# A change to a kernel

A Trainium2 kernel in raw Bass. Each change is traced through the code before it is run; then its result is given, and at the end why.

## The inputs

The reference program's inputs, by name, type and shape:

~~~text
x: float32 [4096, 256]
adj: bool [4096, 4096]
L0_gnn_masked_x: float32 [4096, 256]
L0_gnn_Wlq: float32 [256, 256]
L0_gnn_Wlk: float32 [256, 256]
L0_gnn_Wlv: float32 [256, 256]
L0_gnn_blv: float32 [256]
L0_gnn_Wgq: float32 [256, 256]
L0_gnn_Wgk: float32 [256, 256]
L0_gnn_Wgv: float32 [256, 256]
L0_gnn_bgv: float32 [256]
L0_gnn_Wes: float32 [256, 1]
L0_gnn_Wev: float32 [256, 256]
L0_gnn_bev: float32 [256]
L0_ffn_ln_g: float32 [256]
L0_ffn_ln_b: float32 [256]
L0_ffn_attn_w: float32 [256, 256]
L0_ffn_attn_b: float32 [256]
L0_ffn_gate_w: float32 [8, 256]
L0_ffn_fc1_w: float32 [8, 1024, 256]
L0_ffn_fc1_b: float32 [8, 1024]
L0_ffn_fc2_w: float32 [8, 256, 1024]
L0_ffn_fc2_b: float32 [8, 256]
L0_ffn_next_w: float32 [256, 256]
L0_ffn_next_b: float32 [256]
~~~

## The kernel

This version passes the check below. Parts that the changes do not touch are left out, as marked.

~~~python
import concourse.bass as bass
from concourse import mybir
from contextlib import ExitStack
fp32 = mybir.dt.float32
fp32r = mybir.dt.float32r
uint8 = mybir.dt.uint8
ALU = mybir.AluOpType
ACT = mybir.ActivationFunctionType
AX = mybir.AxisListType
N, D, E, HID = 4096, 256, 8, 1024
P = 128
KD = D // P
NT = N // P
CH = 512
TG = CH // P
NG = N // CH
# ... lines 17 to 31 left out
def wait(engine, semaphore, value):
    if isinstance(value, int) and value <= 0:
        return
    engine.wait_ge(semaphore, value)
# ... lines 36 to 42 left out
def gnn_moe_kernel(nc, x, mx, mxT, adj, wlqT, wlkT, wgkT, wgqT, wgv, bgv, wes, wlv, blv, wev, bev,
# ... lines 44 to 46 left out
    v_dram = scratch("v_scratch", (NT, P, 2 * D))
# ... lines 48 to 55 left out
    with ctx:
# ... lines 57 to 74 left out
        def sem(name):
            return ctx.enter_context(nc.semaphore(name))
        settled = {}
        def settle(engine):
            if engine.engine not in settled:
                settled[engine.engine] = sem(f"settled_{len(settled)}")
            engine.sem_inc(settled[engine.engine], 1)
# ... lines 82 to 90 left out
        lnT_lo = sb("lnT_lo", [P, KD, N], fp32r)
        slots_at = nc.sbuf_base
        SLOT = CH * 4
        rings_at = slots_at + SLOTS * SLOT
        scores = nc.alloc_sbuf_tensor_at("scores", [P, SLOTS, CH], fp32, offset=slots_at)
        rings = region(rings_at, nc.sbuf_usable_end)
        p_hi = rings("p_hi", [P, 3, CH], fp32r)
        p_all = rings("p_all", [P, 2, CH])
        p_lo = rings("p_lo", [P, 2, CH], fp32r)
        uT_at = rings_at + 7 * SLOT
        uT = rings("uT", [P, KD, CH])
        uT_low = nc.alloc_sbuf_tensor_at("uT_low", [P, KD, CH], fp32r, offset=uT_at)
        uT_high = rings("uT_high", [P, KD, CH], fp32r)
        top_keys = rings("top_keys", [P, CH])
        top_spread = rings("top_spread", [P, TG, P])
        early_end = rings_at + 7 * SLOT + 2 * 2 * SLOT + 2 * SLOT
        q_at = early_end
        q_raw = rings("q_raw", [P, 2, KD, CH])
        q_lo = nc.alloc_sbuf_tensor_at("q_lo", [P, 2, KD, CH], fp32r, offset=q_at)
        q_hi = rings("q_hi", [P, 2, KD, CH], fp32r)
        v_in = rings("v_in", [P, VRING, 2, 2 * D], fp32r)
        adj8 = rings("adj8", [P, 2, 4 * CH], uint8)
        bias = rings("bias", [P, 2, CH])
        mxt = rings("mxt", [P, D])
        dotted = rings("dotted", [P, 2, D])
        extras = rings("extras", [P, 2, 2, TG])
        extra_top = rings("extra_top", [P, 2, TG])
        top = rings("top", [P, 2, TG])
        extra_gap = rings("extra_gap", [P, 2, TG])
        extra_exp = rings("extra_exp", [P, 2, 2, TG])
        coefs = rings("coefs", [P, 6, TG])
        den, extra_sum, local_top = coefs[:, 3], coefs[:, 4], coefs[:, 5]
        TAIL = SLOTS - 9
        tail = region(slots_at + TAIL * SLOT, rings_at)
        w_all = nc.alloc_sbuf_tensor_at("w_all", [P, 4, KD, D], fp32, offset=slots_at + TAIL * SLOT)
        w_low = tail("w_low", [P, 4, KD, D], fp32r)
        w_high = tail("w_high", [P, 4, KD, D], fp32r)
        gv_b = tail("gv_b", [P, D])
        attc_b = tail("attc_b", [P, D])
        a = region(slots_at, slots_at + TAIL * SLOT)
        xg = a("xg", [P, 2, TG, D])
        lnf = a("lnf", [P, 2, TG, D])
        mg_raw_at = slots_at + 2 * 2 * TG * D * 4
        mg_lo = a("mg_lo", [P, 2, KD, CH], fp32r)
        mg_raw = nc.alloc_sbuf_tensor_at("mg_raw", [P, 2, KD, CH], fp32, offset=mg_raw_at)
        mg_hi = a("mg_hi", [P, 2, KD, CH], fp32r)
        wq_in = a("wq_in", [P, 2, KD, D])
        wgv_in = a("wgv_in", [P, KD, D])
        qw = a("qw", [P, KD, D])
        qw_hi = a("qw_hi", [P, KD, D], fp32r)
        qw_lo = a("qw_lo", [P, KD, D], fp32r)
        q_out = a("q_out", [P, KD, CH])
        st6 = a("st6", [P, TG, 6])
        mv = a("mv", [P, 2, TG, 2])
        veps = a("veps", [P, TG])
        mhalf = a("mhalf", [P, TG])
        rstd = a("rstd", [P, 2, TG])
        lng = a("lng", [P, KD])
        lnb = a("lnb", [P, KD])
        xsum = a("xsum", [P, KD, NG])
        xtotal = a("xtotal", [P, KD])
        xbar_c = a("xbar_c", [P, KD, P])
        lnb_c = a("lnb_c", [P, KD, P])
        ones = a("ones", [P, P])
        share = a("share", [P, P])
        blv_row = a("blv_row", [1, D])
        wlv0_b = a("wlv0_b", [P, D])
        a2 = region(rings_at, early_end)
        vst = a2("vst", [P, 2, TG, 2 * D], fp32r)
        pa = ExitStack()
        tr_ps = [ps(pa, f"tr_ps{k}") for k in range(KD)]
        q_ps = [ps(pa, f"q_ps{k}") for k in range(KD)]
        qw_ps = ps(pa, "qw_ps")
        gw_ps = ps(pa, "gw_ps")
        row_ps = ps(pa, "row_ps")
        attc_ps = ps(pa, "attc_ps")
        x_in = [sem(f"x_in{i}") for i in range(2)]
        mg_in = [sem(f"mg_in{i}") for i in range(2)]
        wq_loaded, wg_loaded, w_loaded, rows_loaded, wlv_loaded = (
            sem(n) for n in ("wq_loaded", "wg_loaded", "w_loaded", "rows_loaded", "wlv_loaded"))
        ident_ready, consts_ready, ones_ready = sem("ident_ready"), sem("consts_ready"), sem("ones_ready")
        stats_done, mv_ready, veps_ready, rstd_ready, ln_ready = (
            sem(n) for n in ("stats_done", "mv_ready", "veps_ready", "rstd_ready", "ln_ready"))
        vhi_ready, vlo_ready, v_stored, tr_done, thi_ready, tlo_ready = (
            sem(n) for n in ("vhi_ready", "vlo_ready", "v_stored", "tr_done", "thi_ready", "tlo_ready"))
        mhi_ready, mlo_ready, mlo_0_ready, q_done, q_copied, q_stored = (
            sem(n) for n in ("mhi_ready", "mlo_ready", "mlo_0_ready", "q_done", "q_copied", "q_stored"))
        qw_done, qw_ready, qwhi_ready, qwlo_ready, gw_done, gw_ready = (
            sem(n) for n in ("qw_done", "qw_ready", "qwhi_ready", "qwlo_ready", "gw_done", "gw_ready"))
        xtotal_ready, xbar_ready, xbar_added, xbar_fixed, lnb_ready, rows_done, attc_done, attg_ready = (
            sem(n) for n in ("xtotal_ready", "xbar_ready", "xbar_added", "xbar_fixed", "lnb_ready", "rows_done",
                             "attc_done", "attg_ready"))
        wlv_ready, whi_ready, wlo_ready, w_stored, row_ready, rows_stored = (
            sem(n) for n in ("wlv_ready", "whi_ready", "wlo_ready", "w_stored", "row_ready", "rows_stored"))
        q_loaded = [sem(f"q_loaded{i}") for i in range(2)]
        adj_in = [sem(f"adj_in{i}") for i in range(2)]
        v_loaded = [sem(f"v_loaded{i}") for i in range(VRING)]
        mx_loaded, qhi_ready, qlo_ready = sem("mx_loaded"), sem("qhi_ready"), sem("qlo_ready")
        def load_queries(sp, n):
            sp.dma_start(q_raw[:, n % 2], q_dram[n]).then_inc(q_loaded[n % 2], 16)
        def load_adjacency(sp, g):
            sp.dma_start(adj8[:, g % 2], adj[g // (KT // 4), g % (KT // 4)]).then_inc(adj_in[g % 2], 16)
        def load_values(sp, i):
            sp.dma_start(v_in[:, i % VRING].bitcast(fp32),
                         v_dram[2 * i % KT:2 * i % KT + 2].rearrange("t p c -> p t c")).then_inc(v_loaded[i % VRING], 16)
        def load_masked_rows(sp, n, j):
            row = j // 2 * (N // 2) + n * RUN + j % 2 * P
            sp.dma_start(mxt[:, :], mx[row:row + P]).then_inc(mx_loaded, 16)
        def groups(eng, group):
            for g in range(2):
                group(g, g % 2)
            with eng.Fori(1, NG // 2 - 1) as h:
                for pp in range(2):
                    group(2 * h + pp, pp, h=h)
            for g in range(NG - 2, NG):
                group(g, g % 2)
        def is_group(g, *which):
            return isinstance(g, int) and g in which
        with nc.Block() as block:
            @block.sync
            def _(sp):
                def load_x(g, pp):
                    sp.dma_start(xg[:, pp], x[bass.ds(g * CH, CH)].rearrange("(t p) d -> p t d", p=P)).then_inc(x_in[pp], 16)
                def load_masked(g, pp):
                    for m in range(2):
                        sp.dma_start(mg_raw[:, pp, :, m * RUN:(m + 1) * RUN],
                                     mxT[:, bass.ds(m * (N // 2) + g * RUN, RUN)].rearrange("(k p) q -> p k q", p=P)).then_inc(mg_in[pp], 16)
                load_x(0, 0)
                for n, w in enumerate((wlqT, wlkT)):
                    sp.dma_start(wq_in[:, n], kblocks(w)).then_inc(wq_loaded, 16)
                load_masked(0, 0)
                load_x(1, 1)
                load_masked(1, 1)
                sp.dma_start(lng[:, :], ln_g).then_inc(rows_loaded, 16)
                sp.dma_start(lnb[:, :], ln_b).then_inc(rows_loaded, 16)
                for n, w in enumerate((wlv, wev, attn_wT, next_wT)):
                    sp.dma_start(w_all[:, n], kblocks(w)).then_inc(w_loaded, 16)
                sp.dma_start(wlv0_b[:, :], wlv[0].partition_broadcast(P)).then_inc(wlv_loaded, 16)
                sp.dma_start(blv_row[:, :], blv[None, :]).then_inc(wlv_loaded, 16)
                def group(g, pp, h=None):
                    if not is_group(g, NG - 2, NG - 1):
                        sp.wait_ge(ln_ready, g + 1)
                        settle(sp)
                        load_x(g + 2, pp)
                    if is_group(g, 0):
                        sp.wait_ge(qw_done, 1)
                        for n, w in enumerate((wgkT, wgqT)):
                            sp.dma_start(wq_in[:, n], kblocks(w)).then_inc(wg_loaded, 16)
                    if not is_group(g, NG - 2, NG - 1):
                        sp.wait_ge(q_done, 2 * g + 2)
                        settle(sp)
                        load_masked(g + 2, pp)
                    if is_group(g, NG - 2):
                        sp.dma_start(wgv_in[:, :, :], kblocks(wgv)).then_inc(wg_loaded, 16)
                        for dst, row in ((gv_b, bgv), (attc_b, attn_b), (wes_b, wes)):
                            sp.dma_start(dst[:, :], row.partition_broadcast(P)).then_inc(rows_loaded, 16)
                        load_adjacency(sp, 0)
                        load_adjacency(sp, 1)
                        sp.wait_ge(q_stored, 32 * (NG - 2))
# ... lines 250 to 258 stand in the diff
                        sp.dma_start(q_dram[bass.ds(g, 1), :, k, :].rearrange("t p q -> p (t q)"), q_out[:, k, :]).then_inc(q_stored, 16)
                groups(sp, group)
            @block.gpsimd
            def _(pool):
                nc.gpsimd.memset(mhalf[:, :], -0.5).then_inc(consts_ready, 1)
                nc.gpsimd.memset(ones[:, :], 1.0).then_inc(consts_ready, 1)
                nc.gpsimd.memset(share[:, :], 1.0 / N).then_inc(consts_ready, 1)
                nc.gpsimd.memset(ident[:, :], 0.0).then_inc(ident_ready, 1)
                pool.wait_ge(ident_ready, 1)
                nc.gpsimd.affine_select(out=ident[:, :], in_=ident[:, :], compare_op=ALU.not_equal, fill=1.0, base=0,
                                        pattern=[[-1, P]], channel_multiplier=1).then_inc(ident_ready, 1)
                pool.wait_ge(consts_ready, 3)
                def reciprocal_deviation(g, pp):
                    pool.wait_ge(mv_ready, 4 * g + 4)
                    settle(pool)
                    nc.gpsimd.tensor_scalar(veps[:, :], mv[:, pp, :, 1], EPS, 0.0, ALU.add, ALU.add).then_inc(veps_ready, 1)
                    pool.wait_ge(veps_ready, g + 1)
                    nc.gpsimd.tensor_tensor(out=rstd[:, pp, :], in0=veps[:, :], in1=mhalf[:, :], op=ALU.pow).then_inc(rstd_ready, 1)
                def low_masked(g, pp):
                    pool.wait_ge(mhi_ready, g + 1)
                    nc.gpsimd.tensor_tensor(out=mg_lo[:, pp, 0], in0=mg_raw[:, pp, 0], in1=mg_hi[:, pp, 0].bitcast(fp32),
                                            op=ALU.subtract).then_inc(mlo_0_ready, 1)
                def group(g, pp, h=None):
                    if not is_group(g, NG - 1):
                        reciprocal_deviation(g + 1, 1 - pp)
                        low_masked(g + 1, 1 - pp)
                    pool.wait_ge(vhi_ready, g + 1)
                    nc.gpsimd.tensor_tensor(out=vst[:, pp, :, D:2 * D], in0=lnf[:, pp],
                                            in1=vst[:, pp, :, 0:D].bitcast(fp32), op=ALU.subtract).then_inc(vlo_ready, 1)
                reciprocal_deviation(0, 0)
                low_masked(0, 0)
                groups(pool, group)
            @block.vector
            def _(dve):
                def moments(g, pp, h):
                    dve.wait_ge(x_in[pp], 16 * h + 16)
                    for j in range(TG):
                        nc.vector.bn_stats(st6[:, j], xg[:, pp, j]).then_inc(stats_done, 1)
                    dve.wait_ge(stats_done, 4 * g + 4)
                    settle(dve)
                    for j in range(TG):
                        nc.vector.bn_aggr(mv[:, pp, j], st6[:, j]).then_inc(mv_ready, 1)
                def low_masked(g, pp):
                    dve.wait_ge(mhi_ready, g + 1)
                    nc.vector.tensor_tensor(mg_lo[:, pp, 1], mg_raw[:, pp, 1], mg_hi[:, pp, 1].bitcast(fp32),
                                            ALU.subtract).then_inc(mlo_ready, 1)
                def group(g, pp, h=None):
                    h = g // 2 if h is None else h
                    dve.wait_ge(rstd_ready, g + 1)
                    for j in range(TG):
                        last = nc.vector.tensor_scalar(lnf[:, pp, j, 1:D], xg[:, pp, j, 1:D], mv[:, pp, j, 0:1], rstd[:, pp, j:j + 1],
                                                       ALU.subtract, ALU.mult)
                    last.then_inc(ln_ready, 1)
                    if not is_group(g, NG - 1):
                        moments(g + 1, 1 - pp, h + pp)
                    if is_group(g, 0):
                        dve.wait_ge(qwhi_ready, 1)
                        nc.vector.tensor_tensor(qw_lo[:, :, :], qw[:, :, :], qw_hi[:, :, :].bitcast(fp32),
                                                ALU.subtract).then_inc(qwlo_ready, 1)
                        low_masked(0, 0)
                    for k in range(KD):
                        dve.wait_ge(thi_ready, 2 * g + k + 1)
                        nc.vector.tensor_tensor(lnT_lo[:, k, bass.ds(g * CH, CH)], tr_ps[k][:, :],
                                                lnT_hi[:, k, bass.ds(g * CH, CH)].bitcast(fp32), ALU.subtract).then_inc(tlo_ready, 1)
                    if not is_group(g, NG - 1):
                        low_masked(g + 1, 1 - pp)
                nc.vector.memset(lnf[:, :, :, 0:1], 1.0).then_inc(ones_ready, 1)
                moments(0, 0, 0)
                dve.wait_ge(qw_done, 1)
                for m in range(KD):
                    nc.vector.tensor_scalar(qw[:, m], qw_ps[:, m * D:(m + 1) * D], qw_ps[:, m * D:m * D + 1], None,
                                            ALU.subtract).then_inc(qw_ready, 1)
                dve.wait_ge(ones_ready, 1)
                groups(dve, group)
                dve.wait_ge(w_loaded, 64)
                dve.wait_ge(wlv_loaded, 32)
                for k in range(KD):
                    nc.vector.tensor_tensor(w_all[:, WLV, k], w_all[:, WLV, k], wlv0_b[:, :], ALU.subtract).then_inc(wlv_ready, 1)
                dve.wait_ge(wlv_ready, 2)
                nc.vector.tensor_copy(w_all[0:1, WLV, 0, :], blv_row[:, :]).then_inc(wlv_ready, 1)
                dve.wait_ge(thi_ready, 2 * NG)
                nc.vector.tensor_reduce(xtotal[:, :], xsum[:, :, :], AX.X, ALU.add).then_inc(xtotal_ready, 1)
                dve.wait_ge(xtotal_ready, 1)
                dve.wait_ge(consts_ready, 3)
                for k in range(KD):
                    nc.vector.tensor_scalar(xbar_c[:, k], share[:, :], xtotal[:, k:k + 1], None, ALU.mult).then_inc(xbar_ready, 1)
                dve.wait_ge(rows_loaded, 16 * 5)
                dve.wait_ge(attc_done, 1)
                nc.vector.tensor_tensor(attc_b[:, :], attc_ps[:, 0:D], attc_b[:, :], ALU.add).then_inc(row_ready, 1)
                dve.wait_ge(xbar_added, 1)
                nc.vector.tensor_scalar(xbar_c[0:1, 0], gw_ps[0:1, 0:P], -1.0, 1.0, ALU.mult, ALU.add).then_inc(xbar_fixed, 1)
                dve.wait_ge(rows_done, 1)
                nc.vector.tensor_tensor(gv_b[:, :], row_ps[:, 0:D], gv_b[:, :], ALU.add).then_inc(row_ready, 1)
                nc.vector.tensor_copy(wg_b[:, :], row_ps[:, D:2 * D]).then_inc(row_ready, 1)
            @block.scalar
            def _(act):
                def high_masked(g, pp, h):
# ... lines 356 to 363 stand in the diff
                    if is_group(g, 0):
                        high_masked(0, 0, 0)
                    for k in range(KD):
                        act.wait_ge(tr_done, 2 * g + k + 1)
                        nc.scalar.activation(lnT_hi[:, k, bass.ds(g * CH, CH)], tr_ps[k][:, :], ACT.Copy,
                                             accum_out=xsum[:, k, bass.ds(g, 1)]).then_inc(thi_ready, 1)
                    if not is_group(g, NG - 1):
                        high_masked(g + 1, 1 - pp, h + pp)
                    if is_group(g, 0):
                        act.wait_ge(rows_loaded, 16 * 2)
                        act.wait_ge(consts_ready, 3)
                        for k in range(KD):
                            nc.scalar.activation(lnb_c[:, k], ones[:, :], ACT.Copy, scale=lnb[:, k:k + 1]).then_inc(lnb_ready, 1)
                    if is_group(g, NG - 1):
                        act.wait_ge(q_loaded[0], 16)
                        nc.scalar.activation(q_hi[:, 0], q_raw[:, 0], ACT.Copy).then_inc(qhi_ready, 1)
                    wait(act, q_stored, 32 * g)
                    for k in range(KD):
                        act.wait_ge(q_done, 2 * g + k + 1)
                        nc.scalar.activation(q_out[:, k, :], q_ps[k][:, :], ACT.Copy).then_inc(q_copied, 1)
                    if is_group(g, 1):
                        act.wait_ge(w_loaded, 64)
                        act.wait_ge(attc_done, 1)
                        for k in range(KD):
                            nc.scalar.activation(w_all[:, WATT, k], w_all[:, WATT, k], ACT.Copy,
                                                 scale=lng[:, k:k + 1]).then_inc(attg_ready, 1)
                    if is_group(g, NG - 2):
                        act.wait_ge(gw_done, 1)
                        nc.scalar.activation(wq_in[:, 0], gw_ps[:, :].rearrange("p (k n) -> p k n", k=KD), ACT.Copy).then_inc(gw_ready, 1)
# ... lines 393 to 398 stand in the diff
                    for m in range(KD):
                        for k in range(KD):
                            last = nc.tensor.matmul(out[:, m * D:(m + 1) * D], wq_in[:, 0, k, m * P:(m + 1) * P], wq_in[:, 1, k, :],
                                                    start=k == 0, stop=k == KD - 1)
                    last.then_inc(done, 1)
                def group(g, pp, h=None):
                    def queries(m):
                        pe.wait_ge(mlo_ready, g + 1)
                        pe.wait_ge(mlo_0_ready, g + 1)
                        if m == 0:
                            wait(pe, q_copied, 2 * g)
                        ms = slice(m * P, (m + 1) * P)
                        split_product(nc, q_ps[m][:, :],
                                      [(qw_hi[:, k, ms], qw_lo[:, k, ms]) for k in range(KD)],
                                      [(mg_hi[:, pp, k], mg_lo[:, pp, k]) for k in range(KD)]).then_inc(q_done, 1)
                    if is_group(g, NG - 1):
                        queries(0)
                    pe.wait_ge(ln_ready, g + 1)
                    wait(pe, tlo_ready, 2 * g)
                    for k in range(KD):
                        for j in range(TG):
                            last = nc.tensor.transpose(tr_ps[k][:, j * P:(j + 1) * P], lnf[:, pp, j, k * P:(k + 1) * P], ident[:, :])
                        last.then_inc(tr_done, 1)
                    if is_group(g, 0):
                        pe.wait_ge(qwlo_ready, 1)
                    if not is_group(g, NG - 1):
                        queries(0)
                    queries(1)
                    if is_group(g, 1):
                        pe.wait_ge(lnb_ready, 2)
                        pe.wait_ge(w_loaded, 64)
                        for k in range(KD):
                            last = nc.tensor.matmul(attc_ps[:, 0:D], lnb_c[:, k], w_all[:, WATT, k], start=k == 0, stop=k == KD - 1)
                        last.then_inc(attc_done, 1)
                    if is_group(g, NG - 2):
                        pe.wait_ge(wg_loaded, 32)
                        fold(gw_ps, gw_done)
                pe.wait_ge(wq_loaded, 32)
                fold(qw_ps, qw_done)
                pe.wait_ge(ident_ready, 2)
                groups(pe, group)
                pe.wait_ge(xbar_ready, 2)
                pe.wait_ge(gw_ready, 1)
                for k in range(KD):
                    last = nc.tensor.matmul(gw_ps[:, 0:P], ones[:, :], xbar_c[:, k], start=k == 0, stop=k == KD - 1)
                last.then_inc(xbar_added, 1)
                pe.wait_ge(wg_loaded, 48)
                pe.wait_ge(xbar_fixed, 1)
                for n, w in enumerate((wgv_in, wq_in[:, 0])):
                    for k in range(KD):
                        last = nc.tensor.matmul(row_ps[:, n * D:(n + 1) * D], xbar_c[:, k], w[:, k, :],
                                                start=k == 0, stop=k == KD - 1)
                last.then_inc(rows_done, 1)
        pa.close()
        pb = ExitStack()
        s_ps = [ps(pb, f"s_ps{i}") for i in range(3)]
        u_ps = [ps(pb, f"u_ps{k}") for k in range(KD)]
        kept_ps = ps(pb, "kept_ps")
        mb_ps = ps(pb, "mb_ps")
        mt_ps = ps(pb, "mt_ps")
        score_done, bias_ready, masked, kept, centred = (
            sem(n) for n in ("score_done", "bias_ready", "masked", "kept", "centred"))
        phi_ready, pall_ready, plo_ready, pv_done = (sem(n) for n in ("phi_ready", "pall_ready", "plo_ready", "pv_done"))
        turned, local_ready, top_ready, spread_ready, spread_done = (
            sem(n) for n in ("turned", "local_ready", "top_ready", "spread_ready", "spread_done"))
        extra_dotted, extra_topped, gap_ready, extra_exped = (
            sem(n) for n in ("extra_dotted", "extra_topped", "gap_ready", "extra_exped"))
        u0_copied, u1_copied, uhigh_ready, ulow_ready, u_stored = (
            sem(n) for n in ("u0_copied", "u1_copied", "uhigh_ready", "ulow_ready", "u_stored"))
        sum_done, gsum_ready, den_ready, rden_ready, coef_ready, coef_stored = (
            sem(n) for n in ("sum_done", "gsum_ready", "den_ready", "rden_ready", "coef_ready", "coef_stored"))
        STEPS = TILES + LAG
        def ends_block(t):
            x = t - LAG
            return x // KT - 1 if x >= KT and x % KT == 0 else None
        with nc.Block() as block:
            @block.sync
            def _(sp):
                sp.wait_ge(v_stored, 16 * NG)
                for i in range(VRING):
                    load_values(sp, i)
                sp.wait_ge(row_ready, 3)
                for r, row in enumerate((gv_b, attc_b)):
                    sp.dma_start(rows_dram[r], row[:, :]).then_inc(rows_stored, 16)
                sp.wait_ge(wlo_ready, 4)
                sp.dma_start(whi_dram, w_high[:, :, :, :].bitcast(fp32)).then_inc(w_stored, 16)
                sp.dma_start(wlo_dram, w_low[:, :, :, :].bitcast(fp32)).then_inc(w_stored, 16)
                for t in range(STEPS + 8):
                    n, k = divmod(t, KT)
                    if t % 4 == 0 and 2 <= t // 4 + 1 < TILES // 4:
                        sp.wait_ge(bias_ready, t)
                        load_adjacency(sp, t // 4 + 1)
                    i = (t - LAG + 4) // 2
                    if (t - LAG) % 2 == 0 and VRING <= i < TILES // 2:
                        sp.wait_ge(pv_done, 2 * i - 4)
                        load_values(sp, i)
                    if k == 1 and 1 <= n < BLOCKS - 1:
                        sp.wait_ge(score_done, KT * n)
                        load_queries(sp, n + 1)
                    if k in (7, 13, 19, 25) and n < BLOCKS:
                        m = 4 * n + (k - 7) // 6 + 1
                        if m < 4 * BLOCKS:
                            sp.wait_ge(extra_dotted, 2 * m)
                            load_masked_rows(sp, m // 4, m % 4)
                    ended = ends_block(t - 3)
                    if ended is not None:
                        sp.wait_ge(ulow_ready, 2 * ended + 2)
                        sp.dma_start(uhi_dram[ended], uT_high[:, :, :].bitcast(fp32)).then_inc(u_stored, 16)
                        sp.dma_start(ulo_dram[ended], uT_low[:, :, :].bitcast(fp32)).then_inc(u_stored, 16)
                    ended = ends_block(t - 6)
                    if ended is not None:
                        sp.wait_ge(coef_ready, 3 * ended + 3)
                        sp.dma_start(coef_dram[ended], coefs[:, 0:3]).then_inc(coef_stored, 16)
                sp.wait_ge(w_stored, 32)
                sp.wait_ge(rows_stored, 32)
                sp.wait_ge(u_stored, 32 * BLOCKS)
                sp.wait_ge(coef_stored, 16 * BLOCKS)
            @block.gpsimd
            def _(pool):
                def bias_of(t):
                    if t % 4 == 0:
                        g = t // 4
                        pool.wait_ge(adj_in[g % 2], 16 * (g // 2) + 16)
                    wait(pool, masked, t - 1)
                    nc.gpsimd.tensor_scalar(bias[:, t % 2], adj8[:, t // 4 % 2, t % 4 * CH:(t % 4 + 1) * CH], -MASKED, MASKED,
                                            ALU.mult, ALU.add).then_inc(bias_ready, 1)
                def low_weight(y):
                    pool.wait_ge(phi_ready, y + 1)
                    pool.wait_ge(pall_ready, y + 1)
                    wait(pool, pv_done, y - 1)
                    nc.gpsimd.tensor_tensor(out=p_lo[:, y % 2], in0=p_all[:, y % 2], in1=p_hi[:, y % 3].bitcast(fp32),
                                            op=ALU.subtract).then_inc(plo_ready, 1)
                def low_queries(n, k):
                    pool.wait_ge(qhi_ready, n + 1)
                    nc.gpsimd.tensor_tensor(out=q_lo[:, n % 2, k], in0=q_raw[:, n % 2, k], in1=q_hi[:, n % 2, k].bitcast(fp32),
                                            op=ALU.subtract).then_inc(qlo_ready, 1)
                def low_result(n, k):
                    pool.wait_ge(uhigh_ready, n + 1)
                    pool.wait_ge(sum_done, n + 1)
                    nc.gpsimd.tensor_tensor(out=uT_low[:, k], in0=uT[:, k], in1=uT_high[:, k].bitcast(fp32),
                                            op=ALU.subtract).then_inc(ulow_ready, 1)
                low_queries(0, 0)
                low_queries(0, 1)
                bias_of(0)
                for n in range(4):
                    pool.wait_ge(whi_ready, n + 1)
                    nc.gpsimd.tensor_tensor(out=w_low[:, n], in0=w_all[:, n], in1=w_high[:, n].bitcast(fp32),
                                            op=ALU.subtract).then_inc(wlo_ready, 1)
                    bias_of(n + 1) if n == 0 else None
                for t in range(STEPS):
                    n, k = divmod(t, KT)
                    if t > 0 and t + 1 < TILES:
                        bias_of(t + 1)
                    y = t - LAG + AHEAD
                    if 0 <= y < TILES:
                        low_weight(y)
                    if k in (10, 11) and n + 1 < BLOCKS:
                        low_queries(n + 1, k - 10)
                    for d in range(KD):
                        ended = ends_block(t - 1 - d)
                        if ended is not None:
                            low_result(ended, d)
# ... lines 561 to 819 left out
        u_loaded, mt_loaded, x_loaded, b_loaded, w_back, rows_back = (
            sem(n) for n in ("u_loaded", "mt_loaded", "x_loaded", "b_loaded", "w_back", "rows_back"))
        raw_in = [sem(f"raw_in{i}") for i in range(4)]
        out_stored = [sem(f"out_stored{i}") for i in range(2)]
        (ehi_ready, elo_ready, mthi_ready, mtlo_ready, ktpart_ready, kt_ready,
         proj_done, comb_ready, vp_taken, resm_ready, x1_ready) = (sem(n) for n in (
             "ehi_ready", "elo_ready", "mthi_ready", "mtlo_ready", "ktpart_ready", "kt_ready",
             "proj_done", "comb_ready", "vp_taken", "resm_ready", "x1_ready"))
        (half2_ready, cst_done, cmv_ready, cve_ready, crstd_ready, xf_ready, xn_ready, xfa_ready, nt_done, nthi_ready, ntlo_ready,
         att_done, xa_ready, xt_done, xthi_ready, xtlo_ready) = (sem(n) for n in (
             "half2_ready", "cst_done", "cmv_ready", "cve_ready", "crstd_ready", "xf_ready", "xn_ready", "xfa_ready", "nt_done",
             "nthi_ready", "ntlo_ready", "att_done", "xa_ready", "xt_done", "xthi_ready", "xtlo_ready"))
        (fc1_done, gelu_done, hhi_ready, hlo_ready, fc2_done, y_ready, yhi_ready, ylo_ready, z_done, zt_ready, zg_ready, o_ready,
         x1_saved, x1_moved) = (sem(n) for n in (
# ... lines 834 to 845 left out
        y_half_done = sem("y_half_done")
        def last_layer_bank(e, m):
            return h_ps[0] if is_tile(e, E - 1) and m == 1 else zp_ps
        with nc.Block() as block:
            @block.sync
            def _(sp):
                def load_weights(e, i):
                    wait(sp, elo_ready, 8 * e - 6 + 2 * i)
                    settle(sp)
# ... lines 855 to 859 left out
                def load_inputs(n):
                    for m in range(2):
                        row = m * (N // 2) + n * RUN
                        sp.dma_start(mT[:, :, m * RUN:(m + 1) * RUN], mxT[:, bass.ds(row, RUN)].rearrange("(k p) q -> p k q", p=P)).then_inc(mt_loaded, 16)
                    for m in range(2):
                        row = m * (N // 2) + n * RUN
                        tiles = slice(2 * m, 2 * m + 2)
                        sp.dma_start(mx4[:, tiles], mx[bass.ds(row, RUN)].rearrange("(t p) d -> p t d", p=P)).then_inc(x_loaded, 16)
                        sp.dma_start(x4[:, tiles], x[bass.ds(row, RUN)].rearrange("(t p) d -> p t d", p=P)).then_inc(x_loaded, 16)
                def load_tokens(n):
                    wait(sp, x1_ready, 2 * n)
                    settle(sp)
                    load_results(n)
                    load_inputs(n)
                def store(e):
                    for m in range(2):
                        sp.wait_ge(o_ready, 2 * e + m + 1)
                        settle(sp)
                        sp.dma_start(out[bass.ds(m * (N // 2) + e * RUN, RUN)].rearrange("(t p) d -> p t d", p=P),
                                     o4[:, m]).then_inc(out_stored[m], 16)
                def save(n):
                    sp.wait_ge(x1_ready, 2 * n + 2)
                    settle(sp)
                    wait(sp, x1_moved, 16 * n)
                    settle(sp)
                    sp.dma_start(x1_mid[:, :, :], x1_next[:, :, :]).then_inc(x1_saved, 16)
                def body(e, here=True, ahead=True, past=True, beyond=True):
# ... lines 887 to 890 left out
                    if here:
                        sp.wait_ge(x1_saved, 16 * e + 16)
                        settle(sp)
                        wait(sp, o_ready, 2 * e)
                        settle(sp)
# ... lines 896 to 917 left out
            def _(pool):
                def reciprocal_deviation(n, r):
                    pool.wait_ge(cmv_ready, 8 * n + 2 * r + 2)
                    settle(pool)
# ... lines 922 to 931 left out
                def extra_values(n):
                    pool.wait_ge(u_loaded, 48 * n + 48)
                    settle(pool)
                    wait(pool, vp_taken, 4 * n)
                    for tt in range(TG):
                        wait(pool, kt_ready, 4 * n + tt)
                        settle(pool)
# ... lines 939 to 986 left out
            def _(dve):
# ... lines 988 to 1004 left out
                def moments(n, r, tiles):
# ... lines 1006 to 1008 left out
                    settle(dve)
# ... lines 1010 to 1097 left out
            def _(act):
# ... lines 1099 to 1121 left out
                def part(e, j, here=True, ahead=True, past=True, beyond=True):
                    n = e + 1
                    if here:
                        act.wait_ge(fc1_done, 8 * e + j + 1)
                        wait(act, fc2_done, 8 * e + j + 1 - HR)
                        nc.scalar.activation(hf[:, j % HR], h_ps[j % 2][:, :], ACT.Gelu,
                                             bias=b1_c[:, bass.ds(8 * e + j, 1)]).then_inc(gelu_done, 1)
# ... lines 1129 to 1143 left out
                def finish(e, here=True, ahead=True, past=True, beyond=True):
# ... lines 1145 to 1148 left out
                    if here:
                        for k in range(KD):
# ... lines 1151 to 1154 left out
                            nc.scalar.activation(yf[:, k], y_ps[k][:, :], ACT.Identity, bias=b2_c[:, bass.ds(2 * e + k, 1)]).then_inc(y_ready, 1)
# ... lines 1156 to 1316 left out
~~~

## The check

Each version is built for the chip and then run in the instruction-level simulator with its race detector on. The run must end, and the outputs must be finite and agree with the reference within bounds. A version can fail by a data race, a semaphore race, a deadlock, NaN or inf, wrong values, a read of memory that it has not written, or a refusal by the build. The simulator fills memory that was never written with NaN and refuses most reads of bytes that still belong to an earlier tile.

## Change 1, to the kernel above

~~~diff
--- before.py
+++ after.py
@@ -250,9 +250,6 @@
                         load_queries(sp, 0)
                         load_queries(sp, 1)
                         load_masked_rows(sp, 0, 0)
-                    sp.wait_ge(vlo_ready, g + 1)
-                    settle(sp)
-                    sp.dma_start(v_dram[bass.ds(g * TG, TG)].rearrange("t p c -> p t c"), vst[:, pp].bitcast(fp32)).then_inc(v_stored, 16)
                     sp.wait_ge(q_copied, 2 * g + 2)
                     settle(sp)
                     for k in range(KD):
@@ -356,8 +353,14 @@
                     act.wait_ge(mg_in[pp], 32 * h + 32)
                     wait(act, q_done, 2 * g - 2)
                     nc.scalar.activation(mg_hi[:, pp], mg_raw[:, pp], ACT.Copy).then_inc(mhi_ready, 1)
+                def store_values(g, pp):
+                    act.wait_ge(vlo_ready, g + 1)
+                    settle(act)
+                    act.dma_start(v_dram[bass.ds(g * TG, TG)].rearrange("t p c -> p t c"), vst[:, pp].bitcast(fp32)).then_inc(v_stored, 16)
                 def group(g, pp, h=None):
                     h = g // 2 if h is None else h
+                    if not is_group(g, 0):
+                        store_values(g - 1, 1 - pp)
                     act.wait_ge(ln_ready, g + 1)
                     wait(act, v_stored, 16 * (g - 1))
                     nc.scalar.activation(vst[:, pp, :, 0:D], lnf[:, pp], ACT.Copy).then_inc(vhi_ready, 1)
@@ -393,6 +396,7 @@
                 act.wait_ge(qw_ready, 2)
                 nc.scalar.activation(qw_hi[:, :, :], qw[:, :, :], ACT.Copy).then_inc(qwhi_ready, 1)
                 groups(act, group)
+                store_values(NG - 1, (NG - 1) % 2)
             @block.tensor
             def _(pe):
                 def fold(out, done):
~~~

### Trace

1. The diff by hunk.
 - Hunk 1 removes from sync's `group` the wait `vlo_ready >= g + 1`, one `settle(sp)`, and the store of `vst[:, pp]` to `v_dram` (+16 on `v_stored`).
 - Hunk 2 adds `store_values` on scalar and calls it as `store_values(g - 1, 1 - pp)` at the head of each group except 0.
 - Hunk 3 adds `store_values(NG - 1, (NG - 1) % 2)` after scalar's groups.

2. Indices, with NG = 8 and TG = 4. Python groups are 0, 1, 6, 7. `Fori(1, 3)` gives h = 1, 2, hence g = 2..5.
 - g = 1 stores group 0 from slot 0, v_dram rows 0..3.
 - g = 2 (pp 0) stores group 1 from slot 1, rows 4..7.
 - g = 5 stores group 4 from slot 0, rows 16..19.
 - g = 7 stores group 6 from slot 0. The tail stores group 7 from slot 1, rows 28..31.
 All eight groups are stored once, so `v_stored` reaches 128, which is the value sync awaits as `16 * NG`.

3. Can scalar block for ever? At the head of g it waits `vlo_ready >= g`, raised by pool's group g-1.
 - Pool first needs `mv_ready >= 4g + 4`, from vector's `moments(g)` in group g-1. That needs `x_in` for g, which sync loads in its group g-2 after `ln_ready >= g-1`.
 - Pool needs `mhi_ready >= g + 1`, from `high_masked(g)` in scalar's group g-1, already issued.
 - Pool needs `vhi_ready >= g`, also from scalar's group g-1.
 For g = 1: `mhi_ready` 2, `mv_ready` 8, `vhi_ready` 1, none behind the new wait. At the tail, pool's group 7 skips the look-ahead and needs only `vhi_ready` 8. No cycle exists.

4. Does the store read finished bytes? Scalar writes columns 0:D and increments `vhi_ready`. Pool reads those, writes D:2D and increments `vlo_ready`. The DMA follows the wait on that count and `settle(act)`. Both halves are complete.

5. Is slot reuse safe? Group g overwrites the slot of group g-2 after `v_stored >= 16 * (g - 1)`. For g = 2 the count is 16 and stores 0 and 1 have both been issued; for g = 5 the count is 64 and stores 0..4 have been issued. Could store g-1 fill the count while store g-2 still reads? The Trainium skill, in "DMA: Bandwidth & Descriptors", warns of two DMAs in flight sharing one semaphore, with no FIFO completion.

6. That needs comparison with the old ordering. Sync could issue store g-1 on `vlo_ready >= g` and `q_done >= 2g`; neither requires store g-2 complete, since `vhi_ready` g follows only `v_stored >= 16 * (g - 2)`. The same two stores could therefore be outstanding together, with one issuing queue. The change keeps one queue and the same maximum of two; it makes the overlap more regular. Such an overlap can be a hardware hazard, and the check accepted that form. Store g-2 was issued a whole group earlier. It stays a residual risk.

7. Does removing the sync wait free another access? `load_x(g + 2)` waits `ln_ready`, covering vector's reads of `xg`. `load_masked(g + 2)` waits `q_done 2g + 2`, behind `mlo_ready` and `mlo_0_ready`, covering all readers of `mg_raw` and `mg_hi`. The `q_out` store keeps its `q_copied` wait and settle. `lnf` reuse goes through pool's in-order work before `rstd_ready`; the old sync wait came after `load_x(g + 2)` in its group and did not order that reuse.

8. What overwrites `vst` in the next block? It starts at `rings_at`, in the region that ends at `early_end`, under `p_hi`, `p_all`, `p_lo` and part of `uT`. Sync first waits `v_stored >= 128`, then loads values and adjacency group 2. Pool's `bias_of(8)` needs that adjacency. The writers of `p_hi` and `p_all`, and LAG, are in left-out lines; the order from store to adjacency load rests on `v_stored`, whichever queue issued the store. `load_values` also reads `v_dram` only after 128.

9. Operand legality: scalar may issue plain HWDGE copies, SBUF to DRAM, both sides seen as fp32. `settle(act)` creates at most one new semaphore; the printed names stay under the 256 on the core, of which some are reserved. The index expression g - 1 is at least 1 inside the loop.

10. The riskiest access is scalar's rewrite of `vst[:, pp]` with store g-1 in flight. It is closed by `wait(act, v_stored, 16 * (g - 1))` in the same two-store form as before. No fault is certain; the forecast is a pass, with a semaphore or data race on `v_stored` as the remaining doubt.

Verdict before the run: it passes the check (chance of passing: 82 in 100).

### Result

The version failed with a semaphore race.

~~~text
SemaphoreRace: Activation (I-648) waits for semaphore $119 v_stored >= 16, which can be met by Activation (I-605) (incremented it to 16) and also by Activation (I-641) (incremented it to 32): on hardware the wait may pass after either.
~~~

## Trying a fix

Steps 5 and 6 found this fault but accepted it. At g = 2, I-605 is store 0 (to 16), I-641 is store 1 (to 32), and I-648 waits `v_stored >= 16` with both possibly in flight. Each store must wait for all earlier ones before it is issued.

~~~diff
--- before.py
+++ after.py
@@ -357,4 +357,6 @@
                     act.wait_ge(vlo_ready, g + 1)
                     settle(act)
+                    wait(act, v_stored, 16 * g)
+                    settle(act)
                     act.dma_start(v_dram[bass.ds(g * TG, TG)].rearrange("t p c -> p t c"), vst[:, pp].bitcast(fp32)).then_inc(v_stored, 16)
                 def group(g, pp, h=None):
@@ -363,5 +365,4 @@
                         store_values(g - 1, 1 - pp)
                     act.wait_ge(ln_ready, g + 1)
-                    wait(act, v_stored, 16 * (g - 1))
                     nc.scalar.activation(vst[:, pp, :, 0:D], lnf[:, pp], ACT.Copy).then_inc(vhi_ready, 1)
                     if is_group(g, 0):
~~~

Store g is issued only after `v_stored >= 16 * g`, so no uncounted increment is in flight at any of these waits. In group g the call for store g - 1 waits for `16 * (g - 1)`, the removed line's count, so the `vst` slot stays protected. The awaited stores are already issued, so no cycle arises. The remaining doubt is an order that the sync queue once supplied between the value stores and later accesses. Chance of passing: 83 in 100.

The patched version passed the check.

The run confirms that ordering each value store behind all earlier ones ends the race; it was not run on a chip. "Each store must wait for all earlier ones" is too strong: neighbouring stores read different `vst` slots, and only the count on one `v_stored` ties them. The patch therefore orders more than the data needs and gives up two value stores in flight. Scalar issues the stores still. That I-605 and I-641 are stores 0 and 1 follows from the counts 16 and 32, since only `store_values` raises `v_stored`, in program order.

## Why change 1 failed

The rule comes from the Trainium skill, "DMA: Bandwidth & Descriptors": when two DMAs in flight share a semaphore, early engine completions of the later one can fill the count. A chip could therefore overwrite slot 0 while store 0 still reads it (not run). Before the change, no printed wait made store 0 complete before sync issued store 1.

The trace in hindsight. Step 5 asked the right question: "Could store g-1 fill the count while store g-2 still reads?" Step 6 then set it aside with "the check accepted that form", and step 10 called the access closed by the same wait. The assumption was that an equal maximum of two stores in flight makes the two forms equal to the checker.

They differ in the printed code. Before, scalar had already waited in group g-1 for `q_stored >= 32 * (g - 1)`, and sync had issued those `q_out` stores behind store g-2 on the same queue, so their full count showed store g-2 complete. After the change, the value stores went out on scalar's queue, where no `q_out` store followed them, and store g-1 preceded the wait in scalar's own program order. The patched version puts the wait for all earlier stores ahead of each store.

The pass of the kernel before the change does not show that form safe on a chip.

To carry over. When a DMA is moved onto the engine that waits for an earlier DMA's count, list every DMA on that semaphore that can be issued before the wait passes. If a later one can still be in flight beside the awaited one, and no other wait shows the awaited one complete, the count does not say which has landed.
